# A change to a kernel

A Trainium2 kernel in raw Bass. Each change is traced through the code before it is run; then its result is given, and at the end why.

## The kernel

This version passes the check below. Parts that the changes do not touch are left out, as marked.

~~~python
from contextlib import ExitStack
import numpy as np
import concourse.bass as bass
from concourse import mybir
F32 = mybir.dt.float32
F32R = mybir.dt.float32r
I32 = mybir.dt.int32
U32 = mybir.dt.uint32
BF16 = mybir.dt.bfloat16
ALU = mybir.AluOpType
ACT = mybir.ActivationFunctionType
AX = mybir.AxisListType
P = 128
D = 256
T = 2048
NC = T // P
S2 = 1601
NK = 13
REM = S2 - 12 * P
E = 8
FF = 1024
NT0 = T // P + E - 1
NT1 = 2 * T // P + E - 1
EPS = 1e-5
MASKED = -1e30
BEYOND = -3e38
C_ID, C_L, C_L2, C_U, C_ONE = 0, 128, 256, 384, 512
# ... lines 28 to 34 stand in the diff
    a = np.exp(-dt)
    j = np.arange(P)
    gap = (j[None, :] - j[:, None]).astype(np.float64)
    c[:, C_ID:C_ID + P] = np.eye(P)
    c[:, C_L:C_L + P] = np.where(gap >= 0, np.power(a, np.maximum(gap, 0)), 0.0)
    c[:, C_L2:C_L2 + P] = np.power(a, np.minimum(gap + P, 60.0))
# ... lines 41 to 54 left out
class Chain:
    def __init__(self, sem):
        self.sem, self.n = sem, 0
    def step(self, e, made):
        self.n += 1
        made.then_inc(self.sem, 1)
        e.wait_ge(self.sem, self.n)
def build(nc, cst, x, ctx_2048, plen, kmask, g_xattn, g_ffn, W_in, b_in, g_res, g_init, rw0, rb0, w01, w02,
          att_b, rw1, rb1, rw2, rb2, w11, w12, b12, out):
    es = ExitStack()
    with es:
        def sb(name, shape, dt=F32):
            return es.enter_context(nc.sbuf_tensor(name, shape, dt))[:, :]
        def sem(name):
            return es.enter_context(nc.semaphore(name))
        X = sb("X", [P, NC * D]).rearrange("p (c d) -> p c d", d=D)
        WS = [sb(f"WS{i}", [P, 6144]) for i in range(2)]
        KS = sb("KS", [P, E * NK * P], F32R).rearrange("p (h k) -> p h k", h=E)
        V = sb("V", [P, NK * D]).rearrange("p (c d) -> p c d", d=D)
        Z0 = sb("Z0", [P, 4096])
        Z1 = sb("Z1", [P, 4096])
        QS = [sb(f"QS{i}", [P, 2048], F32R).rearrange("p (h q) -> p h q", h=4) for i in range(2)]
        AK = [sb(f"AK{i}", [P, 1024], F32R).rearrange("p (h c) -> p h c", h=8) for i in range(2)]
        AU = [sb(f"AU{i}", [P, 512], F32R).rearrange("p (h c) -> p h c", h=4) for i in range(2)]
# ... lines 79 to 93 stand in the diff
            assert at[0] <= SMN, at[0]
            return SM[:, at[0] - n:at[0]]
        ident, ones = CT[:, C_ID:C_ID + P], CT[:, C_ONE:C_ONE + P]
        gates, tg, attb, gres = sm(4), sm(4), sm(1), sm(2)
        rw0s, rb0s, rb1s, rw2s, rb2s = sm(16), sm(8), sm(8), sm(64), sm(8)
        ssk, ssv, rs, mb = sm(NK), sm(NK), sm(NK), sm(NK)
        st6, mv, rst, rst2, nh = sm(NC * 6), sm(NC * 2), sm(NC), sm(NC), sm(16)
        flag = sm(4)
# ... lines 102 to 110 stand in the diff
        hoh = sm(NK * NC).rearrange("p (j c) -> p j c", c=NC)
        LOH = Z0[:, 2304:2304 + NK * P].rearrange("p (j q) -> p j q", q=P)
        iota128 = CT[:, C_I128:C_I128 + P]
        Win = Z0[:, 0:512].rearrange("p (k n) -> p k n", k=2)
# ... lines 115 to 121 stand in the diff
        XN, XT = HIN, HT
        FXL = [Z0[:, 256 * i:256 * i + 256] for i in range(2)]
        FXT = [Z0[:, 512 + 256 * i:768 + 256 * i] for i in range(2)]
# ... lines 125 to 131 stand in the diff
        MP = [Z0[:, 3328 + 16 * i:3344 + 16 * i] for i in range(2)]
        MX = Z0[:, 3360:3364]
        RT = Z0[:, 3368:3384]
        GR0 = [WS[1][:, 2048 + 256 * i:2304 + 256 * i] for i in range(NC)]
        PT = [Z1[:, 512 * i:512 * i + 512] for i in range(8)]
        PT += [WS[0][:, 2048 + 512 * i:2560 + 512 * i] for i in range(8)]
        ACC = [WS[i][:, 0:2048] for i in range(2)]
        PIECE = 402
        XR = [Z1[:, 256 * i:256 * i + 256] for i in range(4)]
        XG = [Z1[:, 1024 + 1024 * i:2048 + 1024 * i].rearrange("p (k q) -> p k q", k=2) for i in range(2)]
        HR = [Z1[:, 3072 + 512 * i:3584 + 512 * i] for i in range(2)]
        LT = Z0[0:8, 2048:2560]
# ... lines 144 to 168 stand in the diff
        a_silu, v_h, a_h = sem("a_silu"), sem("v_h"), sem("a_h")
        v_x2, v_qn, p_q, t_q, a_q, t_pc, v_pc, v_m, t_m, a_m = (
            sem(n) for n in ("v_x2", "v_qn", "p_q", "t_q", "a_q", "t_pc", "v_pc", "v_m", "t_m", "a_m"))
        t_s, a_p, p_acc, t_v, a_ot, a_rec, t_rec, v_rt, t_ot, v_ot, v_x3 = (
# ... lines 173 to 181 stand in the diff
        def val_done(n, kc, hh):
            before = 80 * n + 4 * kc + 4 * max(0, (kc - 1) // 2)
            return before + hh + (5 if kc and kc % 2 == 0 else 1)
# ... lines 185 to 217 left out
        def _(e):
            def turned(ring, key, ins, done):
# ... lines 220 to 222 left out
                if ring["free"].get(b):
                    e.wait_ge(*ring["free"][b])
# ... lines 225 to 270 left out
            for c in range(NC + 1):
                if c < NC:
                    e.wait_ge(v_xn, c + 1)
# ... lines 274 to 276 left out
                    e.transpose(PB[4 + c % 2][:, P:2 * P], XN[c % 4][:, P:2 * P], ident).then_inc(t_xn, 1)
# ... lines 278 to 284 left out
                             stop=True).then_inc(t_lg, 1)
            def ranks(l):
                n = E * NC * (1 + l)
# ... lines 288 to 294 stand in the diff
            e.matmul(PB[4][:, 0:1], CT[0:1, C_ONE:C_ONE + P], flag[0:1, 1:2], start=True, stop=True).then_inc(t_flag, 1)
            def experts(l, nt, ring, extra):
                up_n = 2 * FF if l == 0 else FF
                def turn_x(i):
                    e.wait_ge(d_xl[l][i % 2], landed(i, 2))
                    turned(ring, ("x", l, i), [FXL[i % 2][:, k * P:k * P + P] for k in range(2)],
                           (a_tr[l], ring["n"] + 1)).then_inc(t_tr[l], 1)
                    bank_of["xt", l, i] = ring["n"]
                def up(c):
                    i, n = divmod(c, 2)
                    w = WS[i % 2][:, 0:2 * up_n].rearrange("p (k n) -> p k n", k=2)
                    if n == 0:
                        e.wait_ge(a_tr[l], bank_of["xt", l, i])
                        e.wait_ge(d_up[l][i % 2], landed(i, 2))
# ... lines 309 to 320 left out
                def down(c):
# ... lines 322 to 325 left out
                    if n == 0:
                        e.wait_ge(d_down[l][i % 2], landed(i, 2))
                        if i >= 2:
                            e.wait_ge(v_y[l], i - 1)
# ... lines 330 to 343 left out
            def keys(c):
                if c % 2 == 0 and 1 <= c // 2 <= NK:
                    k = c // 2 - 1
                    e.wait_ge(v_ka, k + 1)
                    for f in range(2):
                        t = turned(ring0, ("k", k, f), [AK[k % 2][:, 4 * f + h, :].bitcast(F32) for h in range(4)],
                                   (a_tr[0], ring0["n"] + 1))
                        t.then_inc(t_tr[0], 1)
# ... lines 352 to 401 left out
            def values(n, kc):
# ... lines 403 to 407 left out
                for hh in range(4):
                    e.matmul(PB[6][32 * hh:32 * hh + 32, :], V[:, kc, (4 * hf + hh) * 32:(4 * hf + hh) * 32 + 32],
                             PT[(g + hh) % 16], start=kc == 0, stop=kc == NK - 1,
                             tile_position=(0, 32 * hh)).then_inc(t_v, 1)
# ... lines 412 to 434 left out
            for g in range(4):
                for t4 in range(4):
                    c = 4 * g + t4
                    e.wait_ge(v_xr, c + 1)
                    turned(ring, ("xr", c), [XR[c % 4][:, k * P:k * P + P] for k in range(2)],
                           (v_xg, c + 1)).then_inc(t_xr, 1)
                for f in range(9):
                    if f < 8:
# ... lines 443 to 445 left out
                        if m == 0:
                            e.wait_ge(d_rw1, 16)
# ... lines 448 to 460 left out
                    c = 4 * g + t4
                    t = e.transpose(PB[7][:, c * E:c * E + E], LT[:, t4 * P:t4 * P + P], ident[0:8, 0:8])
# ... lines 463 to 468 stand in the diff
        def _(e):
            def stats(c):
                vc.step(e, e.bn_stats(st6[:, 6 * c:6 * c + 6], X[:, c, :]))
                e.bn_aggr(mv[:, 2 * c:2 * c + 2], st6[:, 6 * c:6 * c + 6]).then_inc(vc.sem, 1)
                vc.n += 1
            def inv_std(a=0, b=NC):
                e.wait_ge(vc.sem, vc.n)
                e.tensor_scalar(rst[:, a:b], var[:, a:b], EPS, None, ALU.add).then_inc(v_pw, 1)
            e.memset(CK[:, 12, :], 0.0).then_inc(v_pad, 1)
            e.memset(V[:, 12, :], 0.0).then_inc(v_pad, 1)
# ... lines 479 to 495 left out
            e.tensor_tensor(LOH, lo.unsqueeze(2).broadcast_to([P, NK, P]),
                            iota128.unsqueeze(1).broadcast_to([P, NK, P]), ALU.is_equal).then_inc(v_loh, 1)
# ... lines 498 to 507 left out
            e.scalar_tensor_tensor(cn[:, 15:16], CT[:, C_LAST:C_LAST + 1], wrp[:, 2:3], cn[:, 15:16],
                                   ALU.mult, ALU.add).then_inc(v_cn, 1)
# ... lines 510 to 516 left out
            e.tensor_scalar(rs, rs, 1.0 / (2 * D), EPS, ALU.mult, ALU.add).then_inc(v_pw, 1)
            e.wait_ge(p_pw, 1)
            vc.step(e, e.tensor_scalar(rs, rs, float(np.float32(np.exp(-0.001))), None, ALU.mult))
            def evac_dep(c):
                e.wait_ge(t_dep, c + 1)
                if c >= 2:
                    e.wait_ge(d_dep[c % 2], landed(c - 2, 2))
                e.tensor_tensor(DR[c % 2], PB[6 + c % 2][:, 0:D], bIB, ALU.add).then_inc(v_dep, 1)
            e.wait_ge(d_small, 192)
            for c in range(NK):
                if c >= 3:
                    e.wait_ge(t_dep, c - 1)
                e.scalar_tensor_tensor(U3[c % 3], CK[:, c, :], rs[:, c:c + 1], gIB, ALU.mult, ALU.mult).then_inc(v_u, 1)
# ... lines 530 to 539 left out
            e.tensor_scalar(rst2, rst2, EPS, None, ALU.add).then_inc(v_pw, 1)
            e.wait_ge(p_pw, 3)
            vc.step(e, e.tensor_tensor(rst2, rst2, rst, ALU.mult))
            for k in range(2):
                e.tensor_scalar(Win[:, k, :], Win[:, k, :], gres[:, k:k + 1], None, ALU.mult).then_inc(v_win, 1)
            for c in range(NC + 2):
                if c < NC:
                    if c >= 4:
                        e.wait_ge(t_hin, c - 3)
                    e.tensor_scalar(HIN[c % 4], X[:, c, :], mean[:, c:c + 1], rst2[:, c:c + 1], ALU.subtract,
                                    ALU.mult).then_inc(v_hin, 1)
                b = c - 2
                if 0 <= b < NC:
                    e.wait_ge(t_h, b + 1)
                    e.wait_ge(d_dg[b % 4], landed(b, 4))
# ... lines 555 to 557 left out
                    e.scalar_tensor_tensor(X[:, b, :], DG[b % 4], tg[:, 0:1], X[:, b, :], ALU.mult,
                                           ALU.add).then_inc(v_x1, 1)
                    e.wait_ge(v_x1, b + 1)
                    stats(b)
            def route(l, rb, nt, logits):
                picks = 1 + l
                cc = NC * picks
# ... lines 565 to 577 left out
                if picks == 1:
                    e.tensor_tensor(a3, l3, m1.unsqueeze(2).broadcast_to([P, NC, E]), ALU.subtract).then_inc(v_la[l], 1)
                    e.wait_ge(a_ex[l], 1)
                    vc.step(e, e.tensor_reduce(pr[:, 0:NC], a3, AX.X, ALU.add))
                    vc.step(e, e.reciprocal(pr[:, 0:NC], pr[:, 0:NC]))
                else:
                    vc.step(e, e.scalar_tensor_tensor(l3, oh[:, 0:NC, :], -3.0e38, l3, ALU.mult, ALU.add))
                    pick(1, m2)
                    e.tensor_tensor(tt, m2, m1, ALU.subtract).then_inc(v_la[l], 1)
                    e.wait_ge(a_ex[l], 1)
# ... lines 588 to 590 left out
                e.tensor_scalar(pr[:, 0:cc], pr[:, 0:cc], tg[:, 2 + l:3 + l], None, ALU.mult).then_inc(v_oh[l], 1)
                e.wait_ge(t_rank[l], 1)
                seg = CT[:, C_SEG:C_SEG + n] if picks == 2 else CT[:, C_SEG16:C_SEG16 + n]
                vc.step(e, e.tensor_tensor_scan(inc[:, 0:n], seg, PB[5][:, 0:n], 0.0, ALU.mult, ALU.add))
                vc.step(e, e.tensor_tensor(rk[:, 0:n], inc[:, 0:n], PB[5][:, 0:n], ALU.subtract))
                vc.step(e, e.tensor_tensor(rk[:, 0:n], rk[:, 0:n], PB[4][:, 0:n], ALU.add))
# ... lines 597 to 631 stand in the diff
            vc.step(e, e.tensor_copy(MBH[:, 0:NK], mb))
            vc.step(e, e.tensor_tensor(MBH[:, NK:2 * NK], mb, MBH[:, 0:NK].bitcast(F32), ALU.subtract))
            vc.step(e, e.tensor_copy(ssk, mski))
            e.tensor_reduce(flag[:, 0:1], ssk, AX.X, ALU.max).then_inc(v_flag, 1)
            e.wait_ge(t_flag, 1)
            e.tensor_reduce(flag[0:1, 1:2], PB[4][0:1, 0:P], AX.X, ALU.max).then_inc(v_flag, 1)
            e.wait_ge(t_flag, 2)
            e.tensor_scalar(flag[:, 2:3], PB[4][:, 0:1], 32.0 ** -0.5, None, ALU.mult).then_inc(v_flag, 1)
            e.wait_ge(v_flag, 3)
            def experts(l, nt, extra):
                def gated(c):
                    h = FS[c % 4]
                    e.wait_ge(t_up[l], 2 * c + 2)
                    e.wait_ge(a_silu, c + 1)
                    e.tensor_tensor(h, h, PB[2 * (c % 2) + 1], ALU.mult).then_inc(v_h, 1)
                def out_row(i):
                    y = PB[6 + i % 2][:, 0:D]
                    e.wait_ge(t_down[l], 2 * i + 2)
# ... lines 650 to 659 stand in the diff
                    if c >= 2 and c % 2 == 0:
                        out_row((c - 2) // 2)
                    extra(c)
            def keys(c):
                if c % 2 == 1 and c // 2 < NK:
# ... lines 665 to 669 left out
                    if k >= 2:
                        e.wait_ge(t_tr[0], bank_of["kt", k - 2, 1])
                    e.tensor_copy(a[:, :, 0:32], k3).then_inc(vc.sem, 1)
                    vc.n += 1
                    e.tensor_copy(a[:, :, 32:64], k3)
                    for j, o in ((0, 96), (1, 98)):
                        e.tensor_copy(a[:, :, o:o + 1], MBH[:, j * NK + k:j * NK + k + 1].bitcast(F32)
                                      .unsqueeze(1).broadcast_to([P, E, 1]))
                    e.wait_ge(vc.sem, vc.n)
# ... lines 679 to 686 stand in the diff
                e.tensor_scalar(rst2[:, a:b], rst[:, a:b], flag[:, 2:3], None, ALU.mult).then_inc(v_qn, 1)
            def split(j):
# ... lines 689 to 695 left out
                e.tensor_tensor(au[:, :, 99:100], MX.unsqueeze(2), au[:, :, 97:98].bitcast(F32),
                                ALU.subtract).then_inc(v_m, 1)
# ... lines 698 to 721 left out
            def into_x(n, part):
# ... lines 723 to 727 left out
                elif part == 1:
                    e.wait_ge(t_ot, n + 1)
                    e.wait_ge(v_rt, n + 1)
                    e.tensor_tensor(OT.rearrange("p (g d) -> p g d", d=32),
                                    PB[bank_of["o", n]].rearrange("p (g d) -> p g d", d=32),
                                    RT.unsqueeze(2).broadcast_to([P, 16, 32]), ALU.mult).then_inc(v_ot, 1)
                elif part == 2:
                    e.wait_ge(v_ot, n + 1)
                    e.scalar_tensor_tensor(v, OT.rearrange("p (c d) -> p c d", c=4), tg[:, 1:2], v, ALU.mult,
                                           ALU.add).then_inc(v_x3, 1)
                elif part >= 4 and hf:
                    e.wait_ge(v_x3, n + 1)
# ... lines 740 to 750 left out
            e.wait_ge(t_v, 640)
            for g in range(4):
                for t4 in range(4):
# ... lines 754 to 759 stand in the diff
                    if g >= 2:
                        e.wait_ge(t_hr, 8 * (g - 2) + 8)
                    e.tensor_copy(XG[g % 2][:, :, t4 * P:t4 * P + P],
                                  PB[bank_of["xr", c]][:, 0:D].rearrange("p (k q) -> p k q", k=2)).then_inc(v_xg, 1)
                e.wait_ge(t_lm, 8 * g + 8)
                if g:
                    e.wait_ge(t_lt, g)
# ... lines 767 to 786 stand in the diff
            e.dma_start(CK[:, 0:12, :], ctx_2048[0:12 * P, 0:D].rearrange("(c p) d -> p c d", p=P)).then_inc(d_ctx, 16)
            e.wait_ge(v_pad, 2)
            e.dma_start(CK[0:REM, 12, :], ctx_2048[12 * P:S2, 0:D]).then_inc(d_ctx, 16)
            e.dma_start(V[:, 0:12, :], ctx_2048[0:12 * P, D:2 * D].rearrange("(c p) d -> p c d", p=P)).then_inc(d_ctx, 16)
            e.dma_start(V[0:REM, 12, :], ctx_2048[12 * P:S2, D:2 * D]).then_inc(d_ctx, 16)
# ... lines 792 to 802 stand in the diff
                e.activation(PB[4][:, 0:D], CK[:, c, :], ACT.Square, accum_out=ssk[:, c:c + 1]).then_inc(a_ss, 1)
                e.activation(PB[5][:, 0:D], V[:, c, :], ACT.Square, accum_out=ssv[:, c:c + 1]).then_inc(a_ss, 1)
                e.wait_ge(a_ss, 2 * c + 2)
            for c in range(NC):
# ... lines 807 to 809 left out
                e.activation(HT[c % 4], PB[4 + c % 2][:, 0:D], ACT.Copy).then_inc(a_ht, 1)
            for c in range(NC):
                e.wait_ge(t_xn, c + 1)
                if c >= 4:
                    e.wait_ge(t_lg, c - 3)
                e.activation(XT[c % 4], PB[4 + c % 2][:, 0:D], ACT.Copy).then_inc(a_xt, 1)
            e.wait_ge(v_la[0], 1)
            e.activation(la, la, ACT.Exp).then_inc(a_ex[0], 1)
            def experts(l, nt, extra):
                def turn_x(i):
                    e.wait_ge(t_tr[l], bank_of["xt", l, i])
                    if i >= 2:
                        e.wait_ge(t_up[l], (2 - l) * 2 * (i - 1))
                    e.activation(FXT[i % 2], PB[bank_of["x", l, i]][:, 0:D], ACT.Copy).then_inc(a_tr[l], 1)
                def gated(c):
                    i, n = divmod(c, 2)
                    e.wait_ge(t_up[l], 2 * c + 1 if l == 0 else c + 1)
                    if c >= 4:
                        e.wait_ge(t_down[l], c - 3)
                    if l == 0:
                        e.activation(FS[c % 4], PB[2 * (c % 2)], ACT.Silu).then_inc(a_silu, 1)
                    else:
                        for j in range(4):
                            o = 2 * FF + 4 * n + j
                            t = e.activation(FS[c % 4][:, j * P:j * P + P], PB[c % 4][:, j * P:j * P + P], ACT.Silu,
                                             bias=WS[i % 2][:, o:o + 1])
                        t.then_inc(a_h, 1)
                turn_x(0)
                for c in range(2 * nt + 1):
                    if c < 2 * nt:
                        gated(c)
                    if c % 2 == 0 and c // 2 + 1 < nt:
                        turn_x(c // 2 + 1)
                    extra(c)
            def keys(c):
                if c % 2 == 0 and 1 <= c // 2 <= NK:
                    k = c // 2 - 1
                    for f in range(2):
                        e.wait_ge(t_tr[0], bank_of["kt", k, f])
# ... lines 849 to 877 left out
            def scores(n, kc, hh):
                g = 52 * n + 4 * kc + hh
                e.wait_ge(t_s, g + 1)
                if g >= 16:
                    m, rest = divmod(g - 16, 52)
                    k, h = divmod(rest, 4)
                    e.wait_ge(t_v, val_done(m, k, h))
# ... lines 885 to 887 left out
            def attended(n):
                e.wait_ge(t_v, 80 * n + 80)
                if n:
                    e.wait_ge(v_x3, n)
# ... lines 892 to 902 left out
            e.wait_ge(v_la[1], 1)
            e.activation(tt, tt, ACT.Exp).then_inc(a_ex[1], 1)
            experts(1, NT1, lambda c: None)
        @block.gpsimd
        def _(e):
            e.memset(zero, 0.0).then_inc(p_set, 1)
# ... lines 909 to 927 left out
            e.wait_ge(d_dep[0], landed(NK - 1, 2))
            e.wait_ge(d_dep[1], landed(NK - 2, 2))
            for c in range(NC):
                if c >= 4:
                    e.wait_ge(v_x1, c - 3)
# ... lines 933 to 951 stand in the diff
                c = 4 * qg + t4
                a, qt = AK[j % 2], QT[j % 2]
                q3 = qt.rearrange("p (h d) -> p h d", h=4)
                e.wait_ge(v_qn, 2 if qg else 1)
                if j < 2:
                    e.wait_ge(t_tr[0], bank_of["kt", NK - 1, 1])
                    for o, v in ((96, 1.0), (97, 0.0), (98, 1.0), (99, 0.0)):
                        e.memset(a[:, 0:4, o:o + 1].bitcast(F32), v)
                else:
                    e.wait_ge(t_q, j - 1)
                pc.step(e, e.tensor_scalar(qt, X[:, c, hf * P:hf * P + P], mean[:, c:c + 1], rst2[:, c:c + 1],
                                           ALU.subtract, ALU.mult))
# ... lines 964 to 976 stand in the diff
                for t4 in range(4):
                    for i in range(16):
                        if n == 1 and t4 == 2 and i == 5:
                            power(rst[:, 4:NC], 6)
                        if i == (12 if n == 1 and t4 == 2 else 6) and 4 * n + t4 + 2 < 32:
                            queries(4 * n + t4 + 2)
                        yield
            def scores(n, kc, hh):
# ... lines 985 to 989 left out
                if kc == 1:
                    if n >= 2:
                        e.wait_ge(t_v, 80 * (n - 1))
                    e.tensor_tensor(acc, PT[(g - 4) % 16], PT[g % 16], ALU.add).then_inc(p_acc, 1)
                else:
                    e.wait_ge(p_acc, acc_done(n, kc - 2, hh))
# ... lines 996 to 1019 stand in the diff
            for c in range(0, NC, 4):
                e.dma_start(X[:, c:c + 4, :], x[c * P:(c + 4) * P, :].rearrange("(c p) d -> p c d", p=P)).then_inc(d_x, 16)
            e.dma_start(gIB, g_init[:, 0:D].partition_broadcast(P)).then_inc(d_small, 16)
            e.dma_start(bIB, b_in.partition_broadcast(P)).then_inc(d_small, 16)
            e.dma_start(Win, W_in.rearrange("(k p) n -> p k n", p=P)).then_inc(d_small, 16)
            e.dma_start(gres, g_res).then_inc(d_small, 16)
            e.dma_start(gates[:, 0:2], g_xattn.partition_broadcast(P)).then_inc(d_small, 16)
            e.dma_start(gates[:, 2:4], g_ffn.partition_broadcast(P)).then_inc(d_small, 16)
            e.dma_start(attb, att_b.partition_broadcast(P)).then_inc(d_small, 16)
            e.dma_start(rw0s.rearrange("p (k n) -> p k n", k=2), rw0.rearrange("(k p) n -> p k n", p=P)).then_inc(d_small, 16)
            e.dma_start(rb0s, rb0.partition_broadcast(P)).then_inc(d_small, 16)
            e.dma_start(rb1s, rb1).then_inc(d_small, 16)
            e.dma_start(rw2s.rearrange("p (k n) -> p k n", k=8), rw2.rearrange("(k p) n -> p k n", p=P)).then_inc(d_small, 16)
            e.dma_start(rb2s, rb2.partition_broadcast(P)).then_inc(d_small, 16)
# ... lines 1034 to 1095 stand in the diff
    import concourse.bacc as bacc
    from concourse.bass_utils import run_bass_kernel_spmd
    def arr(a, *shape):
        return np.ascontiguousarray(np.asarray(a).reshape(shape))
# ... lines 1100 to 1107 left out
    ins = {
# ... lines 1109 to 1130 left out
        "w12": blocks(L1_ffn_w2, 8),
        "b12": arr(L1_ffn_b2, E, D),
    }
    nc = bacc.Bacc("TRN2", target_bir_lowering=False, num_devices=1)
    args, arrays = {}, {}
# ... lines 1136 to 1142 stand in the diff
~~~

## The check

Each version is built for the chip and then run in the instruction-level simulator with its race detector on. The run must end, and the outputs must be finite and agree with the reference within bounds. A version can fail by a data race, a semaphore race, a deadlock, NaN or inf, wrong values, a read of memory that it has not written, or a refusal by the build. The simulator fills memory that was never written with NaN and refuses most reads of bytes that still belong to an earlier tile. The race detector takes semaphore waits and drains, with what follows from them, as order. Queue order serves between TensorE's matmuls and transposes, except in the row-tile case below; on another engine it does not order a compute instruction's write after an earlier compute instruction's read, whatever the distance. It also counts as data races, when nothing orders them, two engines on one PSUM bank and 32-partition quadrant, reads included; two matmuls from different row tiles of one tiling mode into one bank and quadrant; and two Pool instructions in which different Q7 cores both read or both write the same 16 partitions, the cores being counted from each operand's start partition. A wait on an engine's compute instruction covers its earlier compute instructions. Most reads of SBUF or PSUM bytes last written under another tensor's name are refused, padding included.

## Change 1, to the kernel above

~~~diff
--- before.py
+++ after.py
@@ -28,7 +28,7 @@
 C_SEG, C_IO8, C_IOT, C_TP, C_SEG16 = 640, 896, 904, 944, 960
 C_PAD, C_LAST, C_UI, C_I128 = 1088, 1089, 1090, 1218
 C_N = 1346
-SMN = 2960
+SMN = 3080
 def constants():
     c = np.zeros((P, C_N), np.float32)
     dt = -np.log(-np.expm1(-0.001))
@@ -79,15 +79,15 @@
         MBH = sb("MBH", [P, 2 * NK], F32R)
         CT = sb("CT", [P, C_N])
         SM = sb("SM", [P, SMN])
-        SI = sb("SI", [P, 128], I32)
+        SI = sb("SI", [P, 168], I32)
         CK = Z1[:, 0:NK * D].rearrange("p (c d) -> p c d", d=D)
         PQ = es.enter_context(nc.psum_tensor("PQ", [P, 2048], F32))[:, :]
         PB = [PQ[:, 512 * i:512 * i + 512] for i in range(4)]
         PB += [es.enter_context(nc.psum_tensor(f"PB{i}", [P, 512], F32))[:, :] for i in range(4, 8)]
         def scratch(name, rows):
             return nc.dram_tensor(name, [rows, D], F32, kind="Internal").ap()
-        dep_d, xs0, ys0, xs1, ys1 = (scratch(n, r) for n, r in (
-            ("dep_d", NK * P), ("xs0", NT0 * P), ("ys0", NT0 * P), ("xs1", NT1 * P), ("ys1", NT1 * P)))
+        dep_d, xn0, xn1, yd = (scratch(n, r) for n, r in (
+            ("dep_d", NK * P), ("xn0", T + 1), ("xn1", T + 1), ("yd", T + 1)))
         at = [0]
         def sm(n):
             at[0] += n
@@ -102,9 +102,12 @@
         lg, la, OH = sm(NC * E), sm(NC * E), sm(2 * NC * E)
         inc, rk = sm(2 * NC * E), sm(2 * NC * E)
         m1, m2, pr, tt, pos = sm(NC), sm(NC), sm(2 * NC), sm(NC), sm(2 * NC)
-        cnt, nti, bi, bas = sm(E), sm(E), sm(E), sm(E)
-        mxx, sc7 = sm(80), sm(280)
+        nti, bi, bas, far = sm(E), sm(E), sm(E), sm(E)
+        tile, lane, tabp = sm(2 * NC), sm(2 * NC), sm(40)
+        mxx, sc7 = sm(40), sm(280)
+        VW = V.rearrange("p c d -> p (c d)")
         plugi, posi, eidi, ntii, mski = SI[:, 0:16], SI[:, 16:48], SI[:, 48:88], SI[:, 88:96], SI[:, 96:109]
+        tabi = SI[:, 128:168]
         leni, poi, poh = SI[:, 109:122], SI[:, 56:69], SI[:, 69:82]
         lenf, vv, hi, lo = sm(NK), sm(NK), sm(NK), sm(NK)
         hst, cn, wrp = sm(NC), sm(NC), sm(4)
@@ -115,7 +118,7 @@
         gIB, bIB = Z0[:, 512:768], Z0[:, 768:1024]
         U3 = [Z0[:, 1024 + 256 * i:1280 + 256 * i] for i in range(3)]
         DR = [Z0[:, 1792 + 256 * i:2048 + 256 * i] for i in range(2)]
-        zero = WS[1][:, 3072:5120]
+        zero = Z1[0:1, 3584:3840]
         HIN = [WS[1][:, 256 * i:256 * i + 256] for i in range(4)]
         HT = [WS[1][:, 1024 + 256 * i:1280 + 256 * i] for i in range(4)]
         DG = [WS[1][:, 2048 + 256 * i:2304 + 256 * i] for i in range(4)]
@@ -125,7 +128,6 @@
         FS = [Z0[:, 1024 + 512 * i:1536 + 512 * i] for i in range(4)]
         FY = [Z0[:, 3072 + 256 * i:3328 + 256 * i] for i in range(2)]
         FB = [Z0[:, 3584 + 256 * i:3840 + 256 * i] for i in range(2)]
-        GR = [Z1[:, 256 * i:256 * i + 256] for i in range(8)]
         RW1 = Z0[:, 0:2048].rearrange("p (k n) -> p k n", k=2)
         QT = [Z0[:, 2048 + 128 * i:2176 + 128 * i] for i in range(2)]
         REC, OT = Z0[:, 2304:2816], Z0[:, 2816:3328]
@@ -144,25 +146,25 @@
         mean = mv.rearrange("p (c s) -> p c s", s=2)[:, :, 0]
         var = mv.rearrange("p (c s) -> p c s", s=2)[:, :, 1]
         d_plen, d_x, d_cst, d_ctx, d_small = (sem(n) for n in ("d_plen", "d_x", "d_cst", "d_ctx", "d_small"))
-        d_clear = [sem("d_clear0"), sem("d_clear1")]
+        d_zero = [sem("d_zero0"), sem("d_zero1")]
         d_dep = [sem(f"d_dep{i}") for i in range(2)]
         d_dg = [sem(f"d_dg{i}") for i in range(4)]
-        d_sc = [[sem(f"d_sc{l}{i}") for i in range(4)] for l in range(2)]
+        d_xn = [[sem(f"d_xn{l}{i}") for i in range(4)] for l in range(2)]
         d_up = [[sem(f"d_up{l}{i}") for i in range(2)] for l in range(2)]
         d_down = [[sem(f"d_down{l}{i}") for i in range(2)] for l in range(2)]
         d_bias = [sem(f"d_bias{i}") for i in range(2)]
         d_xl = [[sem(f"d_xl{l}{i}") for i in range(2)] for l in range(2)]
         d_y = [[sem(f"d_y{l}{i}") for i in range(2)] for l in range(2)]
-        d_gr = [[sem(f"d_gr{l}{i}") for i in range((NC, 8)[l])] for l in range(2)]
-        d_rw1, d_out = sem("d_rw1"), sem("d_out")
+        d_yd = [sem(f"d_yd{g}") for g in range(4)]
+        d_rw1, d_res = sem("d_rw1"), sem("d_res")
         v_pad, p_set, a_tg = sem("v_pad"), sem("p_set"), sem("a_tg")
         v_len, t_plg, v_loh, v_hst, v_cn, v_plug = (sem(n) for n in ("v_len", "t_plg", "v_loh", "v_hst", "v_cn", "v_plug"))
         a_ss, v_pw, p_pw = sem("a_ss"), sem("v_pw"), sem("p_pw")
         v_u, t_dep, v_dep, v_win = sem("v_u"), sem("t_dep"), sem("v_dep"), sem("v_win")
         v_hin, t_hin, a_ht, t_h, v_x1 = sem("v_hin"), sem("t_hin"), sem("a_ht"), sem("t_h"), sem("v_x1")
         v_xn, t_xn, a_xt, t_lg = sem("v_xn"), sem("t_xn"), sem("a_xt"), sem("t_lg")
-        v_la, a_ex, v_oh, t_rank, v_pos, v_eid, v_xs = (
-            [sem(f"{n}{l}") for l in range(2)] for n in ("v_la", "a_ex", "v_oh", "t_rank", "v_pos", "v_eid", "v_xs"))
+        v_la, a_ex, v_oh, t_rank, v_slot, t_tab, v_tab, v_eid = (
+            [sem(f"{n}{l}") for l in range(2)] for n in ("v_la", "a_ex", "v_oh", "t_rank", "v_slot", "t_tab", "v_tab", "v_eid"))
         v_flag, t_flag, v_mbh, v_ka, t_ka = (sem(n) for n in ("v_flag", "t_flag", "v_mbh", "v_ka", "t_ka"))
         t_tr, a_tr, t_up, t_down, v_y = (
             [sem(f"{n}{l}") for l in range(2)] for n in ("t_tr", "a_tr", "t_up", "t_down", "v_y"))
@@ -173,9 +175,14 @@
             sem(n) for n in ("t_s", "a_p", "p_acc", "t_v", "a_ot", "a_rec", "t_rec", "v_rt", "t_ot", "v_ot", "v_x3"))
         t_xr, v_xr, v_xg, t_hr, a_hr, t_lm, v_lt, t_lt = (
             sem(n) for n in ("t_xr", "v_xr", "v_xg", "t_hr", "a_hr", "t_lm", "v_lt", "t_lt"))
-        v_x4 = sem("v_x4")
         vc = Chain(sem("v_own"))
         pc = Chain(sem("p_own"))
+        def slot_table(l):
+            nt, cc = (NT0, NT1)[l], NC * (1 + l)
+            lanes = WS[1][:, 4096 - cc * P:4096].rearrange("p (q n) -> p q n", n=P)
+            hot = WS[1][:, 4096:4096 + cc * nt].rearrange("p (q t) -> p q t", t=nt)
+            vals = (WS[1][:, 4608:4608 + 2 * cc * nt] if l == 0 else VW[:, 0:2 * cc * nt])
+            return lanes, hot, vals.rearrange("p (q s t) -> p q s t", s=2, t=nt)
         bank_of = {}
         def landed(i, slots):
             return 16 * (i // slots + 1)
@@ -288,7 +295,17 @@
                 e.wait_ge(v_oh[l], 1)
                 e.matmul(PB[4][:, 0:n], CT[:, C_U:C_U + P], OH[:, 0:n], start=True, stop=True)
                 e.matmul(PB[5][:, 0:n], ones, OH[:, 0:n], start=True, stop=True).then_inc(t_rank[l], 1)
+            def tables(l):
+                nt, cc = (NT0, NT1)[l], NC * (1 + l)
+                lanes, _, vals = slot_table(l)
+                for q in range(cc):
+                    if q % 8 == 0:
+                        e.wait_ge(v_slot[l], q // 8 + 1)
+                    t = e.matmul(PB[6][:, 0:2 * nt], lanes[:, q, :], vals[:, q, :, :].rearrange("p s t -> p (s t)"),
+                                 start=q == 0, stop=q == cc - 1)
+                t.then_inc(t_tab[l], 1)
             ranks(0)
+            tables(0)
             e.wait_ge(v_flag, 1)
             e.matmul(PB[4][0:1, 0:P], flag[:, 0:1], ident, start=True, stop=True).then_inc(t_flag, 1)
             e.wait_ge(v_flag, 2)
@@ -463,6 +480,7 @@
                 t.then_inc(t_lt, 1)
             e.wait_ge(v_xg, NC)
             ranks(1)
+            tables(1)
             ring1 = {"banks": (4, 5), "n": 0, "free": {}}
             experts(1, NT1, ring1, lambda c: None)
         @block.vector
@@ -597,35 +615,52 @@
                 last = inc[:, 0:n].rearrange("p (e c) -> p e c", e=E)[:, :, cc - 1]
                 vc.step(e, e.tensor_scalar(ntii, last, float(P - 1), None, ALU.add))
                 vc.step(e, e.tensor_single_scalar(ntii, ntii, 7, ALU.arith_shift_right))
-                vc.step(e, e.tensor_scalar(nti, ntii, 1.0, None, ALU.max))
+                vc.step(e, e.tensor_scalar(nti, ntii, 1.0, -1.0, ALU.max, ALU.add))
                 vc.step(e, e.tensor_tensor_scan(bi, ones[:, 0:E], nti, 0.0, ALU.mult, ALU.add))
                 vc.step(e, e.tensor_tensor(bas, bi, nti, ALU.subtract))
-                vc.step(e, e.tensor_scalar(bas, bas, float(P), None, ALU.mult))
+                vc.step(e, e.tensor_scalar(bas, bas, float(P), float(7 * P), ALU.mult, ALU.add))
+                vc.step(e, e.scalar_tensor_tensor(far, CT[:, C_IO8:C_IO8 + E], float(P), bas, ALU.mult, ALU.subtract))
                 r3 = rk[:, 0:n].rearrange("p (e c) -> p e c", e=E)
+                i3 = inc[:, 0:n].rearrange("p (e c) -> p e c", e=E)
+                vc.step(e, e.scalar_tensor_tensor(i3, r3, float(P), far.unsqueeze(2).broadcast_to([P, E, cc]), ALU.is_lt,
+                                                  ALU.mult))
                 vc.step(e, e.tensor_tensor(r3, r3, bas.unsqueeze(2).broadcast_to([P, E, cc]), ALU.add))
+                vc.step(e, e.tensor_tensor(rk[:, 0:n], rk[:, 0:n], inc[:, 0:n], ALU.add))
                 vc.step(e, e.tensor_tensor(rk[:, 0:n], rk[:, 0:n], OH[:, 0:n], ALU.mult))
                 vc.step(e, e.tensor_reduce(pos[:, 0:cc], rk[:, 0:n].rearrange("p (e c) -> p c e", e=E), AX.X, ALU.add))
-                e.tensor_copy(posi[:, 0:cc], pos[:, 0:cc]).then_inc(v_pos[l], 1)
-                b7 = sc7[:, 0:nt * 7].rearrange("p (t e) -> p t e", e=7)
-                vc.step(e, e.tensor_tensor(b7, CT[:, C_IOT:C_IOT + nt].unsqueeze(2).broadcast_to([P, nt, 7]),
-                                           bi[:, 0:7].unsqueeze(1).broadcast_to([P, nt, 7]), ALU.is_ge))
-                vc.step(e, e.tensor_reduce(mxx[:, 0:nt], b7, AX.X, ALU.add))
-                e.tensor_copy(eidi[:, 0:nt], mxx[:, 0:nt]).then_inc(v_eid[l], 1)
+                vc.step(e, e.tensor_copy(posi[:, 0:cc], pos[:, 0:cc]))
+                vc.step(e, e.tensor_single_scalar(posi[:, 0:cc], posi[:, 0:cc], 7, ALU.arith_shift_right))
+                vc.step(e, e.tensor_copy(tile[:, 0:cc], posi[:, 0:cc]))
+                vc.step(e, e.scalar_tensor_tensor(lane[:, 0:cc], tile[:, 0:cc], -float(P), pos[:, 0:cc], ALU.mult, ALU.add))
+                lanes, hot, vals = slot_table(l)
+                vc.step(e, e.tensor_tensor(hot, CT[:, C_IOT:C_IOT + nt].unsqueeze(1).broadcast_to([P, cc, nt]),
+                                           tile[:, 0:cc].unsqueeze(2).broadcast_to([P, cc, nt]), ALU.is_equal))
+                for k in range(picks):
+                    e.tensor_tensor(vals[:, k * NC:(k + 1) * NC, 0, :], hot[:, k * NC:(k + 1) * NC, :],
+                                    CT[:, C_TP:C_TP + NC].unsqueeze(2).broadcast_to([P, NC, nt]), ALU.mult)
+                e.tensor_tensor(vals[:, :, 1, :], hot, pr[:, 0:cc].unsqueeze(2).broadcast_to([P, cc, nt]), ALU.mult)
+                for q in range(0, cc, 8):
+                    e.tensor_tensor(lanes[:, q:q + 8, :], iota128.unsqueeze(1).broadcast_to([P, 8, P]),
+                                    lane[:, q:q + 8].unsqueeze(2).broadcast_to([P, 8, P]), ALU.is_equal).then_inc(v_slot[l], 1)
+                nd = nt - E
+                b7 = sc7[:, 0:nd * 7].rearrange("p (t e) -> p t e", e=7)
+                vc.step(e, e.tensor_tensor(b7, CT[:, C_IOT:C_IOT + nd].unsqueeze(2).broadcast_to([P, nd, 7]),
+                                           bi[:, 0:7].unsqueeze(1).broadcast_to([P, nd, 7]), ALU.is_ge))
+                vc.step(e, e.tensor_reduce(mxx[:, 0:nd], b7, AX.X, ALU.add))
+                e.tensor_copy(eidi[:, E:nt], mxx[:, 0:nd]).then_inc(v_eid[l], 1)
+                e.wait_ge(t_tab[l], 1)
+                e.tensor_copy(tabi[:, 0:nt], PB[6][:, 0:nt]).then_inc(v_tab[l], 1)
+                e.tensor_copy(tabp[:, 0:nt], PB[6][:, nt:2 * nt]).then_inc(v_tab[l], 1)
             inv_std()
             e.wait_ge(p_pw, 4)
             for c in range(NC):
                 if c >= 4:
                     e.wait_ge(t_xn, c - 3)
+                    e.wait_ge(d_xn[0][c % 4], landed(c - 4, 4))
                 e.tensor_scalar(XN[c % 4], X[:, c, :], mean[:, c:c + 1], rst[:, c:c + 1], ALU.subtract,
                                 ALU.mult).then_inc(v_xn, 1)
             e.wait_ge(t_lg, NC)
             route(0, rb0s, NT0, PB[6][:, 0:NC * E].rearrange("p (c e) -> p c e", e=E))
-            e.wait_ge(t_xn, NC)
-            for c in range(NC):
-                if c >= 4:
-                    e.wait_ge(d_sc[0][c % 4], landed(c - 4, 4))
-                e.tensor_scalar(XN[c % 4], X[:, c, :], mean[:, c:c + 1], rst[:, c:c + 1], ALU.subtract,
-                                ALU.mult).then_inc(v_xs[0], 1)
             vc.step(e, e.tensor_scalar(mb[:, 0:NK], mski, -MASKED, MASKED, ALU.mult, ALU.add))
             vc.step(e, e.tensor_scalar(mb[:, 0:NK], mb[:, 0:NK], attb[:, 0:1], None, ALU.add))
             vc.step(e, e.tensor_tensor(mb[:, 12:13], mb[:, 12:13], CT[:, C_PAD:C_PAD + 1], ALU.add))
@@ -650,10 +685,11 @@
                     if i >= 2:
                         e.wait_ge(d_y[l][i % 2], landed(i - 2, 2))
                     if l == 0:
-                        e.tensor_copy(FY[i % 2], y).then_inc(v_y[l], 1)
+                        e.tensor_scalar(FY[i % 2], y, tabp[:, i:i + 1], None, ALU.mult).then_inc(v_y[l], 1)
                     else:
                         e.wait_ge(d_bias[i % 2], landed(i, 2))
-                        e.tensor_tensor(FY[i % 2], y, FB[i % 2], ALU.add).then_inc(v_y[l], 1)
+                        vc.step(e, e.tensor_tensor(FY[i % 2], y, FB[i % 2], ALU.add))
+                        e.tensor_scalar(FY[i % 2], FY[i % 2], tabp[:, i:i + 1], None, ALU.mult).then_inc(v_y[l], 1)
                 for c in range(2 * nt + 1):
                     if c < 2 * nt and l == 0:
                         gated(c)
@@ -679,8 +715,8 @@
                     e.tensor_tensor(a[:, :, 64:96], k3, a[:, :, 0:32].bitcast(F32), ALU.subtract).then_inc(v_ka, 1)
             experts(0, NT0, keys)
             def added(c):
-                e.wait_ge(d_gr[0][c], 16)
-                e.scalar_tensor_tensor(X[:, c, :], GR0[c], pr[:, c:c + 1], X[:, c, :], ALU.mult, ALU.add).then_inc(v_x2, 1)
+                e.wait_ge(d_yd[c // 4], 16)
+                e.tensor_tensor(X[:, c, :], X[:, c, :], GR0[c], ALU.add).then_inc(v_x2, 1)
                 e.wait_ge(v_x2, c + 1)
                 stats(c)
             def query_norms(a, b):
@@ -754,6 +790,7 @@
                     c = 4 * g + t4
                     if c >= 4:
                         e.wait_ge(t_xr, c - 3)
+                        e.wait_ge(d_xn[1][c % 4], landed(c - 4, 4))
                     e.tensor_scalar(XR[c % 4], X[:, c, :], mean[:, c:c + 1], rst[:, c:c + 1], ALU.subtract,
                                     ALU.mult).then_inc(v_xr, 1)
                     e.wait_ge(t_xr, c + 1)
@@ -767,20 +804,7 @@
                 e.tensor_copy(LT, PB[6][0:8, :]).then_inc(v_lt, 1)
             e.wait_ge(t_lt, 4)
             route(1, rb2s, NT1, PB[7][:, 0:NC * E].rearrange("p (c e) -> p c e", e=E))
-            e.wait_ge(t_xr, NC)
-            for c in range(NC):
-                if c >= 4:
-                    e.wait_ge(d_sc[1][c % 4], 2 * landed(c - 4, 4))
-                e.tensor_scalar(XR[c % 4], X[:, c, :], mean[:, c:c + 1], rst[:, c:c + 1], ALU.subtract,
-                                ALU.mult).then_inc(v_xs[1], 1)
             experts(1, NT1, lambda c: None)
-            for c in range(NC):
-                for k in range(2):
-                    s = (2 * c + k) % 8
-                    e.wait_ge(d_gr[1][s], landed(c, 4))
-                    e.scalar_tensor_tensor(X[:, c, :], GR[s], pr[:, k * NC + c:k * NC + c + 1], X[:, c, :], ALU.mult,
-                                           ALU.add).then_inc(v_x4, 1)
-                    e.wait_ge(v_x4, 2 * c + k + 1)
         @block.scalar
         def _(e):
             e.dma_start(CT, cst).then_inc(d_cst, 16)
@@ -792,11 +816,8 @@
             e.dma_start(mski, kmask).then_inc(d_ctx, 16)
             e.wait_ge(d_small, 192)
             e.wait_ge(p_set, 1)
-            for i, buf, nt in ((0, xs0, NT0), (1, xs1, NT1)):
-                v = buf.rearrange("(p r) d -> p (r d)", p=P)
-                for r in range(0, nt, 8):
-                    k = min(8, nt - r)
-                    e.dma_start(v[:, r * D:(r + k) * D], zero[:, 0:k * D]).then_inc(d_clear[i], 16)
+            for l, buf in ((0, xn0), (1, xn1)):
+                e.dma_start(buf[0:1, :], zero).then_inc(d_zero[l], 16)
             e.activation(tg, gates, ACT.Tanh).then_inc(a_tg, 1)
             e.wait_ge(d_ctx, 80)
             for c in range(NK):
@@ -933,19 +954,29 @@
                 e.indirect_dma_start(DG[c % 4], None, dep_d, bass.IndirectOffsetOnAxis(
                     ap=plugi[:, c:c + 1].bitcast(U32), axis=0)).then_inc(d_dg[c % 4], 16)
             power(rst, 4)
-            e.wait_ge(v_pos[0], 1)
-            e.wait_ge(d_clear[0], 48)
-            for c in range(NC):
-                e.wait_ge(v_xs[0], c + 1)
-                e.indirect_dma_start(xs0, bass.IndirectOffsetOnAxis(ap=posi[:, c:c + 1].bitcast(U32), axis=0),
-                                     XN[c % 4], None).then_inc(d_sc[0][c % 4], 16)
-            def fetched(g):
-                for c in range(4 * g, 4 * g + 4):
-                    e.indirect_dma_start(GR0[c], None, ys0, bass.IndirectOffsetOnAxis(
-                        ap=posi[:, c:c + 1].bitcast(U32), axis=0)).then_inc(d_gr[0][c], 16)
-            e.wait_ge(d_y[0][0], landed(NT0 - 1, 2))
-            e.wait_ge(d_y[0][1], landed(NT0 - 2, 2))
-            e.wait_ge(v_y[0], NT0)
+            def experts(l, nt, xn, into, **add):
+                def fetch(i):
+                    if i >= 2:
+                        e.wait_ge(t_tr[l], bank_of["xt", l, i - 2])
+                    e.indirect_dma_start(FXL[i % 2], None, xn, bass.IndirectOffsetOnAxis(
+                        ap=tabi[:, i:i + 1].bitcast(U32), axis=0)).then_inc(d_xl[l][i % 2], 16)
+                def give(i):
+                    e.wait_ge(v_y[l], i + 1)
+                    if l == 1 and i:
+                        e.wait_ge(d_y[l][(i - 1) % 2], landed(i - 1, 2))
+                    e.indirect_dma_start(into, bass.IndirectOffsetOnAxis(ap=tabi[:, i:i + 1].bitcast(U32), axis=0),
+                                         FY[i % 2], None, **add).then_inc(d_y[l][i % 2], 16)
+                e.wait_ge(v_tab[l], 2)
+                e.wait_ge(d_zero[l], 16)
+                for i in range(4):
+                    e.wait_ge(d_xn[l][i], landed(NC - 1, 4))
+                fetch(0)
+                fetch(1)
+                for i in range(nt):
+                    if i + 2 < nt:
+                        fetch(i + 2)
+                    give(i)
+            experts(0, NT0, xn0, yd)
             def queries(j):
                 n, t4 = divmod(j, 4)
                 qg, hf = divmod(n, 2)
@@ -964,13 +995,8 @@
                 e.tensor_copy(a[:, 0:4, 64:96], q3)
                 pc.step(e, e.tensor_copy(a[:, 0:4, 0:32], q3))
                 e.tensor_tensor(a[:, 0:4, 32:64], q3, a[:, 0:4, 0:32].bitcast(F32), ALU.subtract).then_inc(p_q, 1)
-            fetched(0)
             power(rst[:, 0:4], 5)
-            queries(0)
-            queries(1)
-            for g in range(1, 4):
-                fetched(g)
-            for j in range(2, 6):
+            for j in range(6):
                 queries(j)
             def maxima(n):
                 yield
@@ -996,24 +1022,10 @@
                     e.tensor_tensor(acc, acc, PT[g % 16], ALU.add).then_inc(p_acc, 1)
             interleaved(maxima, scores, lambda *a: None, lambda n: None, lambda n: None, lambda n, part: None)
             power(rst, 7)
-            e.wait_ge(v_pos[1], 1)
-            e.wait_ge(d_clear[1], 80)
-            for c in range(NC):
-                e.wait_ge(v_xs[1], c + 1)
-                for k in range(2):
-                    j = k * NC + c
-                    e.indirect_dma_start(xs1, bass.IndirectOffsetOnAxis(ap=posi[:, j:j + 1].bitcast(U32), axis=0),
-                                         XR[c % 4], None).then_inc(d_sc[1][c % 4], 16)
-            e.wait_ge(d_y[1][0], landed(NT1 - 1, 2))
-            e.wait_ge(d_y[1][1], landed(NT1 - 2, 2))
-            for c in range(NC):
-                if c >= 4:
-                    e.wait_ge(v_x4, 2 * (c - 4) + 2)
-                for k in range(2):
-                    s = (2 * c + k) % 8
-                    j = k * NC + c
-                    e.indirect_dma_start(GR[s], None, ys1, bass.IndirectOffsetOnAxis(
-                        ap=posi[:, j:j + 1].bitcast(U32), axis=0)).then_inc(d_gr[1][s], 16)
+            e.wait_ge(d_res, 64)
+            experts(1, NT1, xn1, out, compute_op=ALU.add)
+            for i in range(2):
+                e.wait_ge(d_y[1][i], landed(NT1 - 1 - (NT1 - 1 - i) % 2, 2))
         @block.sync
         def _(e):
             e.dma_start(leni, plen).then_inc(d_plen, 16)
@@ -1034,62 +1046,73 @@
             for c in range(NK):
                 e.wait_ge(v_dep, c + 1)
                 e.dma_start(dep_d[c * P:(c + 1) * P, :], DR[c % 2]).then_inc(d_dep[c % 2], 16)
-            def experts(l, nt, xs, ys, w_up, w_down):
+            def experts(l, nt, w_up, w_down, free):
                 up_n = 4 * FF if l == 0 else 2 * FF + 8
                 regs = {}
+                def row(i, n):
+                    return bass.ds(regs[i] * n, n) if i >= E else slice(i * n, i * n + n)
                 def load_up(i):
                     if i >= 2:
                         e.wait_ge(t_up[l], (2 - l) * 2 * (i - 1))
                         if l == 1:
                             e.wait_ge(a_h, 2 * (i - 1))
-                    regs[i] = e.value_load(eidi[0:1, i:i + 1], min_val=0, max_val=E - 1)
-                    e.dma_start(WS[i % 2][:, 0:up_n], w_up[bass.ds(regs[i] * P, P), :]).then_inc(d_up[l][i % 2], 16)
+                    if i >= E:
+                        if i == E:
+                            e.wait_ge(v_eid[l], 1)
+                        regs[i] = e.value_load(eidi[0:1, i:i + 1], min_val=0, max_val=E - 1)
+                    e.dma_start(WS[i % 2][:, 0:up_n], w_up[row(i, P), :]).then_inc(d_up[l][i % 2], 16)
                 def load_down(i):
                     if i >= 2:
                         e.wait_ge(t_down[l], 2 * (i - 2) + 2)
-                    e.dma_start(WS[i % 2][:, 4096:6144], w_down[bass.ds(regs[i] * P, P), :]).then_inc(d_down[l][i % 2], 16)
+                    e.dma_start(WS[i % 2][:, 4096:6144], w_down[row(i, P), :]).then_inc(d_down[l][i % 2], 16)
                     if l == 1:
                         if i >= 2:
                             e.wait_ge(v_y[l], i - 1)
-                        e.dma_start(FB[i % 2], b12[bass.ds(regs[i], 1), :].partition_broadcast(P)
-                                    ).then_inc(d_bias[i % 2], 16)
-                def load_x(i):
-                    if i >= 2:
-                        e.wait_ge(t_tr[l], bank_of["xt", l, i - 2])
-                    e.dma_start(FXL[i % 2], xs[i * P:(i + 1) * P, :]).then_inc(d_xl[l][i % 2], 16)
+                        e.dma_start(FB[i % 2], b12[row(i, 1), :].partition_broadcast(P)).then_inc(d_bias[i % 2], 16)
                 for i in range(2):
-                    load_x(i)
+                    free(i)
                     load_up(i)
                     load_down(i)
-                load_x(2)
                 for c in range(1, 2 * nt + 1):
                     i = c // 2
                     if c % 2:
                         if i + 2 < nt:
                             load_up(i + 2)
-                        if i + 3 < nt:
-                            load_x(i + 3)
-                    else:
-                        if i + 1 < nt:
-                            load_down(i + 1)
-                        e.wait_ge(v_y[l], i)
-                        e.dma_start(ys[(i - 1) * P:i * P, :], FY[(i - 1) % 2]).then_inc(d_y[l][(i - 1) % 2], 16)
-            e.wait_ge(v_eid[0], 1)
-            for i in range(4):
-                e.wait_ge(d_sc[0][i], 64)
-            e.wait_ge(d_clear[0], 48)
-            e.wait_ge(d_clear[1], 80)
-            experts(0, NT0, xs0, ys0, w01, w02)
+                    elif i + 1 < nt:
+                        load_down(i + 1)
+            for c in range(NC):
+                e.wait_ge(v_xn, c + 1)
+                e.dma_start(xn0[1 + c * P:1 + (c + 1) * P, :], XN[c % 4]).then_inc(d_xn[0][c % 4], 16)
+            def free0(i):
+                if i == 1:
+                    e.wait_ge(t_tab[0], 1)
+                    for k in range(4):
+                        e.wait_ge(d_xn[0][k], landed(NC - 1, 4))
+            experts(0, NT0, w01, w02, free0)
+            for i in range(2):
+                e.wait_ge(d_y[0][i], landed(NT0 - 1 - (NT0 - 1 - i) % 2, 2))
+            for g in range(4):
+                e.dma_start(WS[1][:, 2048 + 1024 * g:3072 + 1024 * g].rearrange("p (c d) -> p c d", d=D),
+                            yd[1 + 512 * g:513 + 512 * g, :].rearrange("(c p) d -> p c d", p=P)).then_inc(d_yd[g], 16)
             e.wait_ge(t_down[0], 2 * NT0)
             e.dma_start(RW1, rw1.rearrange("(k p) n -> p k n", p=P)).then_inc(d_rw1, 16)
-            e.wait_ge(v_eid[1], 1)
-            for i in range(4):
-                e.wait_ge(d_sc[1][i], 128)
-            experts(1, NT1, xs1, ys1, w11, w12)
-            for c in range(NC):
-                e.wait_ge(v_x4, 2 * c + 2)
-                e.dma_start(out[c * P:(c + 1) * P, :], X[:, c, :]).then_inc(d_out, 16)
-            e.wait_ge(d_out, 16 * NC)
+            for g in range(4):
+                e.wait_ge(v_x3, 2 * g + 2)
+                e.dma_start(out[1 + 512 * g:513 + 512 * g, :].rearrange("(c p) d -> p c d", p=P),
+                            X[:, 4 * g:4 * g + 4, :]).then_inc(d_res, 16)
+            e.wait_ge(t_v, 640)
+            def stored():
+                for c in range(NC):
+                    e.wait_ge(v_xr, c + 1)
+                    e.dma_start(xn1[1 + c * P:1 + (c + 1) * P, :], XR[c % 4]).then_inc(d_xn[1][c % 4], 16)
+            def free1(i):
+                if i == 1:
+                    stored()
+                    e.wait_ge(t_tab[1], 1)
+            experts(1, NT1, w11, w12, free1)
+            e.wait_ge(d_res, 64)
+            for i in range(2):
+                e.wait_ge(d_y[1][i], landed(NT1 - 1 - (NT1 - 1 - i) % 2, 2))
 def kernel(x, ctx_2048, mask_BxS2_if0, mask_BxS2_ik0, g_xattn, g_ffn, L0_xattn_W_in, L0_xattn_b_in, L0_xattn_g_res,
            L0_xattn_g_init, L0_ffn_router_w, L0_ffn_router_b, L0_ffn_w1, L0_ffn_w2, L1_xattn_b, L1_ffn_rw1,
            L1_ffn_rb1, L1_ffn_rw2, L1_ffn_rb2, L1_ffn_w1, L1_ffn_b1, L1_ffn_w2, L1_ffn_b2):
@@ -1136,7 +1159,7 @@
     for name, a in ins.items():
         arrays["in_" + name] = a
         args[name] = nc.dram_tensor("in_" + name, a.shape, mybir.dt.from_np(a.dtype), kind="ExternalInput").ap()
-    out = nc.dram_tensor("out_0", (T, D), F32, kind="ExternalOutput").ap()
+    out = nc.dram_tensor("out_0", (T + 1, D), F32, kind="ExternalOutput").ap()
     build(nc, out=out, **args)
     r = run_bass_kernel_spmd(nc, [arrays], core_ids=[0])
-    return np.asarray(r.results[0]["out_0"]).reshape(1, T, D)
+    return np.ascontiguousarray(np.asarray(r.results[0]["out_0"])[1:].reshape(1, T, D))
~~~

### Trace

1. The hunks, in order.
- SMN goes from 2960 to 3080; SI goes from 128 to 168 columns.
- DRAM: `xs/ys` give way to `xn0, xn1, yd`, each with T+1 rows.
- New `far`, `tile`, `lane`, `tabp`, `tabi`, `VW`; `mxx` is 40; `cnt` is gone.
- `zero` moves from `WS[1][:, 3072:5120]` to `Z1[0:1, 3584:3840]`; `GR` is gone.
- Semaphores: `d_zero`, `d_xn`, `d_yd`, `d_res`, `v_slot`, `t_tab`, `v_tab` replace `d_clear`, `d_sc`, `d_gr`, `d_out`, `v_pos`, `v_xs`, `v_x4`.
- `slot_table(l)` uses WS[1] and V. TensorE gets `tables(l)` into PB[6].
- Vector: `route` builds slots by a new numbering, `out_row` scales by `tabp`, `added` adds GR0, and XN/XR wait on `d_xn`.
- Scalar: two one-row zero DMAs replace the clears.
- Pool: `fetch` and `give` for both layers.
- Sync: XN/XR stores, `free`, yd loads, out stores and the final waits.
- Host: out has T+1 rows and row 0 is dropped.

2. Small space. Removed from SM: cnt 8 and 40 of mxx, 48 in all. Added: far 8, tile 32, lane 32, tabp 40, 112 in all. The net is 64 against 120 more in SMN. `tabi` is SI 128:168, 40 columns for NT1 = 39. The growth is 640 bytes a partition.

3. `slot_table`. For l=0, cc=16 and nt=23: lanes are WS[1] 2048:4096, hot 4096:4464, vals 4608:5344. For l=1, cc=32 and nt=39: lanes 0:4096, hot 4096:5344, vals V 0:2496 of 3328. Nothing overlaps within a layer. Does a weight load overwrite WS[1] while the table matmuls read it? `free0(1)` waits `t_tab[0]` and all the XN stores, whose tiles are WS[1] 0:1024, and this precedes `load_up(1)`. `free1(1)` waits `t_tab[1]`. Tile 0 loads only WS[0]. Closed.

4. Slot numbering. nti = max(tiles,1)-1 counts the overflow tiles, bi is its running sum, and bas = 128*(bi-nti)+896. A rank r ≥ 128 gives r+bas, so r=128 with no earlier overflow gives 1024, which is tile 8. A rank r < 128 adds far = 128e-bas, giving 128e+r. Tiles 0..7 are therefore experts 0..7, matching `slice(i * n, i * n + n)` for i < E. From tile 8 on, the expert is the count of bi ≤ t-8, over nd = 15 or 31 entries. The arithmetic is sound, provided that C_IO8 holds 0..7 and C_TP holds token+1; their fills are left out.

5. The table matmul. `PB[6][:, 0:2 * nt]` is 46 or 78 columns, one accumulation group with start at q=0. The lanes for q are covered by `v_slot` q//8+1. The vals writes precede the first lanes write on Vector, and a wait on an instruction covers earlier ones. Vector reads PB[6] after `t_tab`. The logits in PB[6] were read before `route` got this far. Closed.

6. Padding slots. An empty slot sums to 0, so its index is row 0 and its weight 0. `fetch` reads xn row 0, which the zero DMA fills. Tile weights multiply y by 0, so row 0 receives zeros. The real rows are written by `xn0[1 + c * P:...]`, and Pool waits all four `d_xn` at 64. Closed for values.

7. Does `give` for l=0 order its writes? `if l == 1 and i:` waits for the previous scatter only in layer 1. In layer 0, give(21) waits `v_y` 22, and FY's reuse guarantees only give(19). So give(20) and give(21) may be in flight together, and where both tiles hold padding, both write yd row 0. Real rows are disjoint there, since each token has one pick. This is an unordered write pair on bytes nobody reads; whether the detector resolves rows of a scatter is not printed, though the earlier version's xs0 scatters also overlapped in time with disjoint rows.

8. In layer 1 the accumulating scatter reads out row 0, which no line writes. Its result is dropped on the host by `[1:]`. Whether an external output starts filled is not shown. Other out rows are stored under `d_res` 64, which Pool waits before its first add. The repeated index inside one DMA is only row 0.

9. The moved `zero`. Who uses Z1[0, 3584:3840]? Pool memsets it and Scalar waits `p_set` 1. CK ends at 13*256 = 3328, so context loading does not touch it. The two DMAs `e.dma_start(buf[0:1, :], zero).then_inc(d_zero[l], 16)` read it. Later users: `PT = [Z1[:, 512 * i:512 * i + 512] for i in range(8)]` puts PT[7] at Z1 3584:4096, and `HR[1]` is Z1 3584:4096 as well.

10. Which waits order those reads before PT[7] is overwritten? In the old version Sync waited `d_clear[0]` 48 and `d_clear[1]` 80 before `experts(0, ...)`, so both sets of clears had landed before any weights came into WS[1]. Both waits are removed. The only wait on d_zero is `e.wait_ge(d_zero[l], 16)` in Pool's `experts`. With l=0 it waits d_zero[0], early. With l=1 it waits d_zero[1], after `interleaved(...)`, `power(rst, 7)` and `d_res` 64.

11. By then the attention has run. Scores fill `PT[g % 16]`, and g=7 (n=0, kc=1, hh=3) gives PT[7], read by the value matmuls and by Pool's `tensor_tensor(acc, PT[(g - 4) % 16], PT[g % 16], ALU.add)`. The writing line of Scalar's `scores` is in the left-out 885 to 887, but PT[7] must be written before these reads. Could anything else cover the second zero DMA? Left-out lines are unchanged and cannot name d_zero. The first DMA's completion on d_zero[0] says nothing about the second: the Trainium skill's DMA page states that completion is not FIFO per issuing engine, and only the full count means that it is done. Scalar's program order orders the issue of the DMA, not its read of SBUF. So the read of Z1[0, 3584:3840] by the xn1 clear and the write of PT[7] have no ordering path. In time they lie far apart, so values stay right; the detector goes by waits.

12. Remaining places. The GR0 loads into WS[1] 2048:6144 wait for both `d_y[0]` parities, at landed(22) and landed(21); these follow v_y of the last tiles and hence the last down matmuls. The out stores read X after `v_x3` 2g+2, and later statistics only read X. XR reuse waits `d_xn[1]`. FXL reuse waits the transposes of tile i-2, and `out_row` for l=1 steps through vc before scaling in place.

13. Weighing. The xn1 zero-row DMA against the write to PT[7] is unordered on every schedule and comes in attention, before layer 1's row-0 accumulation. The yd row-0 pair would be the same kind of fault and slightly earlier. The unwritten out row 0 ranks below both, because it depends on how the output is filled. The forecast is a data race, with the lost wait on the second clear as the surest ground.

Verdict before the run: it fails with a data race (chance of passing: 12 in 100).

### Result

The version failed with a data race.

~~~text
RaceCondition: Single-core race (core 0)
WRITE(yd) without proper synchronization with prior op WRITE(yd) that updates d_y00 to 176, but this WRITE only waited on d_y00 >= 160. Both are SDMA packets (numbered per (queue, engine) ring, over the whole run, in the order their producers registered them): prior is packets on SWDGE queue 0 (qPoolDynamic) engines 0,1,2,3,4,5,6,7,8,9,10,11,12,13,14,15 (#59 on engine 0); current is packets on SWDGE queue 0 (qPoolDynamic) engines 0,1,2,3,4,5,6,7,8,9,10,11,12,13,14,15 (#60 on engine 0): the two DMAs spray these bytes over their engines differently (or the simulator does not know which engine mo [cut]
Prior Instruction I-12166 :  PL DMACopy out=[dt.float32@yd_set:[[256, 2049], [1, 256]]] in=[dt.float32@Z0_set+3072:[[4096, 128], [1, 256]], dt.uint32@SI_set+148:[[168, 128], [1, 1]], R[Pool_last_index_12164]] queue=qPoolDynamic mode=Copy oob_is_err=True cce_op=AluOpType.bypass single_packet=False ant_dge_precooked=False  update:S[d_y00]+=16
Current Instruction I-12170 :  PL DMACopy out=[dt.float32@yd_set:[[256, 2049], [1, 256]]] in=[dt.float32@Z0_set+3328:[[4096, 128], [1, 256]], dt.uint32@SI_set+149:[[168, 128], [1, 1]], R[Pool_last_index_12168]] queue=qPoolDynamic mode=Copy oob_is_err=True cce_op=AluOpType.bypass single_packet=False ant_dge_precooked=False  update:S[d_y01]+=16
~~~

## Why change 1 failed

Another version passed the same check. Against the failing version (the hunks that bear on the fault; 6 others are left out):

~~~diff
--- before.py
+++ after.py
@@ -87,7 +87,7 @@
         def scratch(name, rows):
             return nc.dram_tensor(name, [rows, D], F32, kind="Internal").ap()
         dep_d, xn0, xn1, yd = (scratch(n, r) for n, r in (
-            ("dep_d", NK * P), ("xn0", T + 1), ("xn1", T + 1), ("yd", T + 1)))
+            ("dep_d", NK * P), ("xn0", P + T), ("xn1", P + T), ("yd", P + T)))
         at = [0]
         def sm(n):
             at[0] += n
@@ -636,8 +636,10 @@
                 vc.step(e, e.tensor_tensor(hot, CT[:, C_IOT:C_IOT + nt].unsqueeze(1).broadcast_to([P, cc, nt]),
                                            tile[:, 0:cc].unsqueeze(2).broadcast_to([P, cc, nt]), ALU.is_equal))
                 for k in range(picks):
-                    e.tensor_tensor(vals[:, k * NC:(k + 1) * NC, 0, :], hot[:, k * NC:(k + 1) * NC, :],
-                                    CT[:, C_TP:C_TP + NC].unsqueeze(2).broadcast_to([P, NC, nt]), ALU.mult)
+                    vc.step(e, e.tensor_tensor(row[:, k * NC:(k + 1) * NC], CT[:, C_TP:C_TP + NC],
+                                               lane[:, k * NC:(k + 1) * NC], ALU.subtract))
+                e.scalar_tensor_tensor(vals[:, :, 0, :], row[:, 0:cc].unsqueeze(2).broadcast_to([P, cc, nt]),
+                                       float(P - 1), hot, ALU.add, ALU.mult)
                 e.tensor_tensor(vals[:, :, 1, :], hot, pr[:, 0:cc].unsqueeze(2).broadcast_to([P, cc, nt]), ALU.mult)
                 for q in range(0, cc, 8):
                     e.tensor_tensor(lanes[:, q:q + 8, :], iota128.unsqueeze(1).broadcast_to([P, 8, P]),
@@ -649,7 +651,8 @@
                 vc.step(e, e.tensor_reduce(mxx[:, 0:nd], b7, AX.X, ALU.add))
                 e.tensor_copy(eidi[:, E:nt], mxx[:, 0:nd]).then_inc(v_eid[l], 1)
                 e.wait_ge(t_tab[l], 1)
-                e.tensor_copy(tabi[:, 0:nt], PB[6][:, 0:nt]).then_inc(v_tab[l], 1)
+                e.tensor_scalar(tabi[:, 0:nt], PB[6][:, 0:nt], CT[:, C_TP:C_TP + 1], -1.0, ALU.add,
+                                ALU.add).then_inc(v_tab[l], 1)
                 e.tensor_copy(tabp[:, 0:nt], PB[6][:, nt:2 * nt]).then_inc(v_tab[l], 1)
             inv_std()
             e.wait_ge(p_pw, 4)
@@ -962,12 +965,13 @@
                         ap=tabi[:, i:i + 1].bitcast(U32), axis=0)).then_inc(d_xl[l][i % 2], 16)
                 def give(i):
                     e.wait_ge(v_y[l], i + 1)
-                    if l == 1 and i:
+                    if i:
                         e.wait_ge(d_y[l][(i - 1) % 2], landed(i - 1, 2))
                     e.indirect_dma_start(into, bass.IndirectOffsetOnAxis(ap=tabi[:, i:i + 1].bitcast(U32), axis=0),
                                          FY[i % 2], None, **add).then_inc(d_y[l][i % 2], 16)
                 e.wait_ge(v_tab[l], 2)
-                e.wait_ge(d_zero[l], 16)
+                for z in d_zero:
+                    e.wait_ge(z, 16)
                 for i in range(4):
                     e.wait_ge(d_xn[l][i], landed(NC - 1, 4))
                 fetch(0)
@@ -1093,18 +1097,18 @@
                 e.wait_ge(d_y[0][i], landed(NT0 - 1 - (NT0 - 1 - i) % 2, 2))
             for g in range(4):
                 e.dma_start(WS[1][:, 2048 + 1024 * g:3072 + 1024 * g].rearrange("p (c d) -> p c d", d=D),
-                            yd[1 + 512 * g:513 + 512 * g, :].rearrange("(c p) d -> p c d", p=P)).then_inc(d_yd[g], 16)
+                            yd[P + 512 * g:P + 512 * g + 512, :].rearrange("(c p) d -> p c d", p=P)).then_inc(d_yd[g], 16)
             e.wait_ge(t_down[0], 2 * NT0)
             e.dma_start(RW1, rw1.rearrange("(k p) n -> p k n", p=P)).then_inc(d_rw1, 16)
             for g in range(4):
                 e.wait_ge(v_x3, 2 * g + 2)
-                e.dma_start(out[1 + 512 * g:513 + 512 * g, :].rearrange("(c p) d -> p c d", p=P),
+                e.dma_start(out[P + 512 * g:P + 512 * g + 512, :].rearrange("(c p) d -> p c d", p=P),
                             X[:, 4 * g:4 * g + 4, :]).then_inc(d_res, 16)
             e.wait_ge(t_v, 640)
             def stored():
                 for c in range(NC):
                     e.wait_ge(v_xr, c + 1)
-                    e.dma_start(xn1[1 + c * P:1 + (c + 1) * P, :], XR[c % 4]).then_inc(d_xn[1][c % 4], 16)
+                    e.dma_start(xn1[(c + 1) * P:(c + 2) * P, :], XR[c % 4]).then_inc(d_xn[1][c % 4], 16)
             def free1(i):
                 if i == 1:
                     stored()
~~~

Layer 0's Pool loop scatters each tile into `yd`, and `if l == 1 and i:` skips the wait on the previous scatter. The message's pair is give(20), at SI column 148 = 128+20, which lifts `d_y00` to 176, and give(21), at column 149. give(21) inherits only `d_y00 >= 160`: it waits for `v_y`, and Vector's out_row(20) had waited landed(18, 2) = 16*(9+1) = 160 before reusing `FY[0]`.

Real tokens have separate rows, but each padding slot sums to index 0. The shared bytes are therefore likely row 0, in two adjacent tiles that both hold padding; earlier adjacent pairs were not reported. The rule comes from the message: two DMA writes of the same bytes need proper synchronization, here a semaphore wait. The DMA page agrees that one queue does not order the writes of two DMAs.

The repair's `if i:` makes each scatter wait for the one before, and this cures the race. The new arithmetic gives an empty slot of lane p row p, and a token row 128+token. That ends repeats within one DMA, but two tiles can still share row p, so the wait is what orders them.

A chip would not be harmed by this pair: the padding weight is 0, and the `yd` loads start at row 1, so row 0 is never read. Only the checker objects.

The trace in hindsight. The deciding step is 7: it found the skipped wait, the exact pair 20 and 21, and row 0. The result settles its doubt whether such a pair is reported. Its "guarantees only give(19)" is false: out_row(20) also waited for give(18), the 160 of the message.

Step 13 saw that this pair comes earlier, yet called the lost clear wait "the surest ground"; the message reports the `yd` pair instead. The second fault, the xn1 clear against `PT[7]` in steps 9 to 11, is not run and rests on left-out Scalar lines. The passing version does not have it: `for z in d_zero:` waits for both clears on Pool before any queries feed the scores.

To carry over. When padding slots of an indirect scatter all point to one dummy row, check that each scatter waits for the previous one's full semaphore count, even if the row is never read and buffer reuse already orders every second tile.
